# A change to a kernel

A Trainium2 kernel in Tile. Each change is traced through the code before it is run; then its result is given, and at the end why.

## The inputs

From the reference program:

~~~python
kernel_name = 'mk_conv_attn_hybrid_d4_conv_nchw128_9806b4'
~~~

The reference program's inputs, by name, type and shape:

~~~text
x: float32 [4, 128, 64, 64]
L0_conv_w_value: float32 [128, 128]
L0_conv_b_value: float32 [128]
L0_conv_w_off: float32 [128, 256]
L0_conv_b_off: float32 [256]
L0_conv_w_out: float32 [128, 128]
L0_conv_b_out: float32 [128]
L0_conv_bn_gamma: float32 [128]
L0_conv_bn_beta: float32 [128]
L0_conv_bn_mean: float32 [128]
L0_conv_bn_var: float32 [128]
L1_conv_lin1_w: float32 [128, 128]
L1_conv_lin1_b: float32 [128]
L1_conv_dw_w: float32 [128, 1, 3, 3]
L1_conv_dw_b: float32 [128]
L1_conv_fc_in_w: float32 [128, 32]
L1_conv_mam_in_w: float32 [2, 32, 257]
L1_conv_mam_conv_w: float32 [2, 192, 4]
L1_conv_mam_conv_b: float32 [2, 192]
L1_conv_mam_dt_bias: float32 [2, 1]
L1_conv_mam_A_log: float32 [2, 1]
L1_conv_mam_D: float32 [2, 1]
L1_conv_mam_norm_w: float32 [2, 64]
L1_conv_mam_out_w: float32 [2, 64, 32]
L1_conv_fc_out_w: float32 [32, 128]
L1_conv_bn_g: float32 [128]
L1_conv_bn_b: float32 [128]
L1_conv_conv4_w: float32 [128, 128]
L1_conv_conv4_b: float32 [128]
L2_attn_theta_attn: float32 [8]
L2_attn_phi_ffn: float32 [8]
L2_attn_w1: float32 [2048, 8]
L2_attn_b1: float32 [2048]
L2_attn_w2: float32 [128, 2048]
L2_attn_b2: float32 [128]
L2_attn_gamma1: float32 [128]
L2_attn_beta1: float32 [128]
L2_attn_gamma2: float32 [128]
L2_attn_beta2: float32 [128]
L2_ffn_router_w: float32 [128, 8]
L2_ffn_router_b: float32 [8]
L2_ffn_expert_w: float32 [8, 128, 128]
L2_ffn_expert_b: float32 [8, 128]
L3_attn_W1: float32 [256, 16]
L3_attn_b1: float32 [16]
L3_attn_w2: float32 [16, 1]
L3_attn_b2: float32 [1]
L3_ffn_router_w: float32 [128, 8]
L3_ffn_router_b: float32 [8]
L3_ffn_expert_w: float32 [8, 128, 128]
L3_ffn_expert_b: float32 [8, 128]
~~~

## The kernel

This version passes the check below. Parts that the changes do not touch are left out, as marked.

~~~python
from contextlib import ExitStack
import concourse.bass as bass
import concourse.tile as tile
from concourse import mybir
from concourse.masks import make_identity
from concourse._compat import with_exitstack
F32 = mybir.dt.float32
I32 = mybir.dt.int32
AF = mybir.ActivationFunctionType
ALU = mybir.AluOpType
AX = mybir.AxisListType
PSUM = bass.MemoryType.PSUM
DRAM = bass.MemoryType.DRAM
P = 128
NB = 4
HW = 64
L = HW * HW
NT = L // P
WP = HW + 2
NQ = 4352
PADC = WP * (WP + 1)
G, KP, CG = 8, 9, 16
GK = G * KP
NE = 8
FF = 2048
NFC = FF // P
DI = 64
MAGIC = 12582912.0
TWO_PI_HI = 6.28125
TWO_PI_LO = 0.0019353071795864769
INV_TWO_PI = 0.15915494309189535
HALF_PI = 1.5707963267948966
COLS = [
    ("bn0_g", 1), ("bn0_b", 1), ("bn0_m", 1), ("bn0_v", 1), ("b_out", 1),
    ("lin1_b", 1), ("dw_w", 9), ("dw_b", 1), ("bn_g", 1), ("bn_b", 1),
    ("conv4_b", 1), ("norm_w", 1), ("cb_B", 1), ("cb_C", 1),
    ("ffn_b1", NFC), ("ffn_b2", 1), ("att_b1", 1),
]
ROWS = [
    ("b_value", P), ("b_off", G * 27), ("tm_bias", 2 * 192), ("dt_bias", 2),
    ("A_log", 2), ("D", 2), ("theta", 8), ("phi", 8), ("gamma1", P),
    ("beta1", P), ("gamma2", P), ("beta2", P), ("router_b2", NE),
    ("router_b3", NE), ("att_b2", 1),
]
def _places(fields):
    at, out = 0, {}
    for name, n in fields:
        out[name] = slice(at, at + n)
        at += n
# ... lines 50 to 55 stand in the diff
            self.tc, self.engine = tc, engine
        def __getattr__(self, name):
            op = getattr(self.engine, name)
            return lambda *args, **kwargs: self.tc.keep_in_program_order(op(*args, **kwargs))
    def __init__(self, tc):
        for name in ("tensor", "vector", "scalar", "gpsimd"):
            setattr(self, name, self.Engine(tc, getattr(tc.nc, name)))
class Kernel:
    def __init__(self, ctx, tc, ins, out):
        self.tc, self.nc, self.ins, self.out = tc, tc.nc, ins, out
        nc = self.nc
        self.const = ctx.enter_context(tc.tile_pool(name="const", bufs=1))
        self.X = self.const.tile([P, NB * L], F32, name="X")
        self.cols = self.const.tile([P, NCOLS], F32, name="cols")
        self.rows = self.const.tile([P, NROWS], F32, name="rows")
        nc.scalar.dma_start(self.cols, ins["cols"])
        nc.scalar.dma_start(self.rows, ins["rows"].partition_broadcast(P))
        self.ident = self.const.tile([P, P], F32, name="ident")
        make_identity(nc, self.ident)
        self.ones = self.const.tile([P, P], F32, name="ones")
        nc.vector.memset(self.ones, 1.0)
        self.eps5 = self.const.tile([P, 1], F32, name="eps5")
        nc.vector.memset(self.eps5, 1e-5)
        self.halfpi = self.const.tile([P, 1], F32, name="halfpi")
        nc.vector.memset(self.halfpi, HALF_PI)
    def col(self, name):
        return self.cols[:, COL[name]]
    def row(self, name):
        return self.rows[:, ROW[name]]
    def load(self, pool, name, shape, view=None, eng=None):
        t = pool.tile(shape, F32, name=f"w_{name}")
        (eng or self.nc.scalar).dma_start(t, self.ins[name] if view is None else view)
        return t
    def layer0(self):
        tc, nc, X = self.tc, self.nc, self.X
        R, R2 = 1, 2
        W, W2 = 2 * R + 3, 2 * R2 + 3
        E = R2 + 1
        NR = HW // 2
        TG = 4
        NQS = NR // TG
        NO = 27
        M = TG * G
        TW = HW + 2 * E
        NWO = P + NO * G
        with ExitStack() as outer:
            fp = outer.enter_context(tc.tile_pool(name="d0x", bufs=1))
            over = fp.tile([1, 1], I32, name="over")
            with ExitStack() as ctx:
                cp = ctx.enter_context(tc.tile_pool(name="d0c", bufs=1))
                sm = ctx.enter_context(tc.tile_pool(name="d0s", bufs=3))
                vp = ctx.enter_context(tc.tile_pool(name="d0v", bufs=1))
                wp = ctx.enter_context(tc.tile_pool(name="d0w", bufs=1))
                qp = ctx.enter_context(tc.tile_pool(name="d0q", bufs=2))
                dram = ctx.enter_context(tc.tile_pool(name="d0d", bufs=1, space=DRAM))
                pa = ctx.enter_context(tc.tile_pool(name="d0pa", bufs=2, space=PSUM))
                pp = ctx.enter_context(tc.tile_pool(name="d0pp", bufs=2, space=PSUM))
                pt = ctx.enter_context(tc.tile_pool(name="d0pt", bufs=2, space=PSUM))
                pc = ctx.enter_context(tc.tile_pool(name="d0pc", bufs=1, space=PSUM))
                pr_ = ctx.enter_context(tc.tile_pool(name="d0pr", bufs=1, space=PSUM))
                for n in range(NB):
                    for h in range(2):
                        s = slice(n * L + h * L // 2, n * L + (h + 1) * L // 2)
                        nc.sync.dma_start(X[:, s], self.ins["x"][n][:, h * L // 2:(h + 1) * L // 2])
# ... lines 120 to 127 left out
                nc.vector.tensor_copy(brow[:, 0:P], self.row("b_value"))
                for dst, src, st in ((w, w_off, 32), (brow, self.row("b_off"), 27)):
                    d5 = dst[:, P:].rearrange("p (a x y g) -> p a x y g", a=3, x=3, y=3)
                    s3 = src.rearrange("p (g j) -> p j g", j=st)
                    for a in range(3):
                        for kx in range(3):
                            j0, step = (2 * kx + a, 6) if a < 2 else (18 + kx, 3)
                            nc.vector.tensor_copy(d5[:, a, kx], s3[:, j0:j0 + 2 * step + 1:step, :])
# ... lines 136 to 191 left out
                def statistics(n, nc):
# ... lines 193 to 199 left out
                    pg = pp.tile([P, 512], F32, name="pg", tag="pp")
# ... lines 201 to 207 left out
                    pg2 = pp.tile([P, 512], F32, name="pg2", tag="pp")
# ... lines 209 to 217 left out
                    pb = pp.tile([P, 512], F32, name="pb", tag="pp")
# ... lines 219 to 224 left out
                for _ in statistics(0, nc):
# ... lines 226 to 232 left out
                def columns(n, q):
                    return slice(n * NR + TG * q, n * NR + TG * (q + 1))
                def tents(om, m, r):
                    D = 2 * r + 1
# ... lines 237 to 239 left out
                    for d in range(-r, r + 1):
                        if abs(d) == r:
                            k = R2 + r - 1
                            nc.scalar.activation(tent[:, d + r, :], o, AF.Relu, bias=shift[:, k:k + 1],
                                                 scale=float(d // r))
                        else:
                            nc.scalar.activation(ab, o, AF.Abs, bias=shift[:, d + R2:d + R2 + 1])
                            nc.scalar.activation(tent[:, d + r, :], ab, AF.Relu, bias=self.ones[:, 0:1],
                                                 scale=-1.0)
                    return tent
                def weights(om, tent, wt, m, r):
                    D = 2 * r + 1
                    N = 2 * r + 3
# ... lines 253 to 256 left out
                    Q = wp.tile([P, D, N, C], F32, name=f"Q{r}", tag="Q")
# ... lines 258 to 265 left out
                    product(Q[:, :, D:N, :], 2, D - 2, D)
# ... lines 267 to 291 left out
                def project(a, k):
# ... lines 293 to 298 left out
                    ps = pp.tile([P, 512], F32, name="psp", tag="pp")
# ... lines 300 to 358 left out
                def exceptions(n):
# ... lines 360 to 377 left out
                    for _ in weights(ocf, tents(ocf, G, R2), wt, G, R2):
# ... lines 379 to 412 left out
                products, wts, read = {}, {}, {}
# ... lines 414 to 417 left out
                def multiply(i, s):
# ... lines 419 to 424 left out
                    products[s] = pr
# ... lines 426 to 428 left out
                def accumulate(i, s):
                    if s == 0:
                        sums[i] = pa.tile([P, TG * P], F32, name="acc")
                    for u in range(W):
                        nc.tensor.matmul(sums[i], self.ident, products[s][:, u, :],
                                         start=(s == 0 and u == 0), stop=(s == W - 1 and u == W - 1))
                def cast(i):
                    at_ = wp.tile([P, TG * P], F32, name="at_")
                    for k in range(TG):
                        ks = slice(k * P, (k + 1) * P)
                        nc.scalar.activation(at_[:, ks], sums[i][:, ks], AF.Copy,
                                             scale=fine[:, i * TG + k:i * TG + k + 1])
# ... lines 441 to 455 left out
                def finish(i, oT):
# ... lines 457 to 460 left out
                    nc.scalar.activation(sl, pO, AF.Silu, bias=bbi, scale=bsc)
                    return sl
                def settle(i, sl):
# ... lines 464 to 472 left out
                before = []
                for r in range(-4, LAST_R + 1):
# ... lines 475 to 499 left out
                    def gathering():
                        for a in before:
                            rank(a)
                        for a in before:
# ... lines 504 to 506 left out
                    for k in range(W):
# ... lines 508 to 522 left out
                        if stat is not None:
                            next(stat, None)
                        if r > 0:
                            if k == 0:
                                for a in before:
# ... lines 528 to 530 left out
                                held = None
                            if k == 2:
                                ohc = [onehot(*which(a), "ohc") for a in before]
                            if k == W - 1:
                                for a, oh in zip(before, ohc):
                                    collect(a, oh)
                        if k == 1:
                            if at_ is not None:
                                turn(r - 1, at_)
                        if r > 0:
                            if held is not None:
                                settle(held[0], finish(*held))
                                held = None
                            if k > 0 and left:
                                i, oh = left.pop(0)
                                held = i, spread(i, oh)
                        if k == TG - 1 and nxt is not None and nxt < NB * NQS:
# ... lines 548 to 555 left out
                        if extra is not None:
                            next(extra, None)
                    before = ahead
# ... lines 559 to 567 left out
                pm = pp.tile([P, 512], F32, name="pm", tag="pp")
# ... lines 569 to 575 left out
    def layer0_gather(self):
        tc, nc, X = self.tc, self.nc, self.X
        for n in range(NB):
            for h in range(2):
                s = slice(n * L + h * L // 2, n * L + (h + 1) * L // 2)
                nc.sync.dma_start(X[:, s], self.ins["x"][n][:, h * L // 2:(h + 1) * L // 2])
        with ExitStack() as ctx:
            cp = ctx.enter_context(tc.tile_pool(name="l0c", bufs=1))
            sm = ctx.enter_context(tc.tile_pool(name="l0s", bufs=2))
# ... lines 585 to 595 left out
            b_off = self.row("b_off")
# ... lines 597 to 622 left out
            for h in range(2):
                hs = slice(64 * h, 64 * h + 64)
                nc.gpsimd.iota(bi[hs].rearrange("p (a b) -> p a b", b=3), pattern=[[0, 3], [1, 3]],
                               base=-1, channel_multiplier=1)
                nc.gpsimd.iota(byi[hs].rearrange("p t (a b) -> p t a b", b=3),
# ... lines 628 to 637 left out
            TQ = 4
            N = TQ * GK
            for n in range(NB):
# ... lines 641 to 668 left out
                for b in range(NQ // P):
                    ps = pt.tile([P, 4, P], F32, name="ps", tag="pt")
                    for k, off in enumerate((0, 1, WP, WP + 1)):
                        s = b * P + off
                        nc.tensor.matmul(ps[:, k, :], XP[:, s:s + P], w_value, start=True, stop=False)
                        nc.tensor.matmul(ps[:, k, :], valid_at(s), self.row("b_value")[0:1, :],
# ... lines 675 to 683 left out
                for q in range(NT // TQ):
# ... lines 685 to 697 left out
                    sxy = ip.tile([P, 2, N], F32, name="sxy")
# ... lines 699 to 706 left out
                    fi = ip.tile([P, 2, N], I32, name="fi")
                    fl = ip.tile([P, 2, N], F32, name="fl")
                    up = ip.tile([P, 2, N], F32, name="up")
# ... lines 710 to 718 left out
                    idx = ip.tile([P, N], I32, name="idx", bufs=2)
# ... lines 720 to 722 left out
                    w4 = ip.tile([P, N, 4], F32, name="w4", bufs=2)
# ... lines 724 to 732 left out
                    for h in range(TQ // 4):
# ... lines 734 to 755 left out
                        nc.scalar.activation(sl, pO, AF.Silu, bias=bbi, scale=bsc)
# ... lines 757 to 759 left out
    def layer1(self):
# ... lines 761 to 763 left out
        NG = 8
        GS = NT // NG
        with ExitStack() as ctx:
# ... lines 767 to 772 left out
            pp = ctx.enter_context(tc.tile_pool(name="l1pp", bufs=1, space=PSUM))
# ... lines 774 to 783 left out
            for t, name in ((taps, "taps4"), (out_wT, "out_wT"), (fc_out, "fc_out")):
                nc.scalar.dma_start(t, self.ins[name])
# ... lines 786 to 799 left out
            nc.scalar.activation(nA, self.row("A_log"), AF.Exp)
# ... lines 801 to 804 left out
            CG = pp.tile([P, 2, 512], F32, name="CG")
            YP = pp.tile([P, 2, 512], F32, name="YP")
# ... lines 807 to 815 left out
            def lines(n, b):
# ... lines 817 to 820 left out
                r0, r1 = 8 * b + 1, min(8 * b + 9, HW)
                if b == 0:
                    nc.gpsimd.memset(lp[:, 0, :], 0.0)
                    r0 = 0
# ... lines 825 to 828 left out
                for r, k in ([(0, 1), (1, 8)] if b == 0 else [(r0, r1 - r0)]):
# ... lines 830 to 836 left out
            def conv(n, b, k):
                lp = lps[n, b]
                if k == 0:
                    co = gp.tile([P, 8, HW], F32, name="co")
                    cos[n, b] = co
                    nc.scalar.activation(co, lp[:, 0:8, 0:HW], AF.Copy, scale=dw[:, 0:1])
# ... lines 843 to 846 left out
            def features(n, b):
# ... lines 848 to 853 left out
                for m in range(4):
                    ms = slice(32 * m, 32 * m + 32)
# ... lines 856 to 875 left out
            def take(g, j):
                q = groups[g]
                psv = q.pt
                nc.vector.tensor_tensor(
                    q.tm[:, j, :].rearrange("p (k d e) -> p d k e", k=3, d=2),
                    psv[:, :, 0:192].rearrange("p d (k e) -> p d k e", k=3),
                    self.row("tm_bias").rearrange("p (d k e) -> p d k e", d=2, k=3), ALU.add)
                nc.vector.tensor_tensor(q.u[:, j, :], psv[:, :, 192], self.row("dt_bias"), ALU.add)
# ... lines 884 to 905 left out
            def lengths(g):
# ... lines 907 to 909 left out
                nc.scalar.activation(e, e, AF.Exp)
                nc.vector.tensor_scalar(w, e, 1.0, None, ALU.add)
                nc.scalar.activation(lg, w, AF.Ln)
# ... lines 913 to 931 left out
            def sums(g):
# ... lines 933 to 939 left out
                q.cs = small("cs")
                q.tot, q.wd = small("tot"), small("wd")
                nc.vector.tensor_copy(q.cs, ps[:, 0:8].rearrange("p (d j) -> p j d", d=2))
                nc.vector.tensor_copy(q.tot, ps[:, 8:16].rearrange("p (j d) -> p j d", d=2))
                nc.vector.tensor_sub(q.wd, q.tot, q.cs)
            def decays(g):
# ... lines 946 to 948 left out
                nc.scalar.activation(q.ecs, q.cs, AF.Exp)
                nc.scalar.activation(q.wd, q.wd, AF.Exp)
                for dr in range(2):
                    hs = slice(64 * dr, 64 * dr + 64)
                    nc.scalar.activation(q.et[hs, :], q.tot[hs, :, dr], AF.Exp)
# ... lines 954 to 962 left out
            def skips(g):
                q = groups[g]
                xv = q.tm[:, :, 0:128].rearrange("p j (d e) -> p j d e", d=2)
                for dr in range(2):
                    nc.scalar.activation(xv[:, :, dr, :], xv[:, :, dr, :], AF.Copy,
                                         scale=self.row("D")[:, dr:dr + 1])
            def masks(g):
                q = groups[g]
                q.lm = gp.tile([P, 2, GS, P], F32, name="lm")
                for dr in range(2):
# ... lines 973 to 975 left out
                    nc.scalar.activation(q.lm[:, dr].rearrange("p j t -> p (j t)"), ps, AF.Exp)
# ... lines 977 to 980 left out
            def block(q, dr, j):
                b = j if dr == 0 else GS - 1 - j
                return q.C[64 * dr:64 * dr + 64, b * P:(b + 1) * P]
            def pairs(g, j):
                q = groups[g]
                for dr in range(2):
                    nc.tensor.matmul(CG[:, dr, j * P:(j + 1) * P], q.B[64 * dr:64 * dr + 64, j * P:(j + 1) * P],
                                     block(q, dr, j), start=True, stop=True)
            state, weighted, outs = {}, {}, {}
            def weigh(g, j):
# ... lines 991 to 996 left out
            def update(g, j):
# ... lines 998 to 1006 left out
                for dr in range(2):
                    nc.tensor.matmul(YP[:, dr, c:c + 64], block(q, dr, j), state[0][64 * dr:64 * dr + 64, :],
# ... lines 1009 to 1032 left out
            def behind(n, p):
# ... lines 1034 to 1045 left out
                nc.scalar.activation(ss, ss, AF.Ln, bias=self.eps5, scale=1.0 / DI)
                nc.scalar.activation(ss, ss, AF.Exp, scale=-0.5)
# ... lines 1048 to 1074 left out
            N = NB * NG
# ... lines 1076 to 1078 left out
            for G in range(-AHEAD, N + 1):
                here = 0 <= G < N
                soon = 0 <= G + 1 < N
                later = 0 <= G + 2 < N
                first = 0 <= G + 3 < N
                now = divmod(G + AHEAD, NG) if G + AHEAD < N else None
                nxt = divmod(G + AHEAD + 1, NG) if G + AHEAD + 1 < N else None
                last = divmod(G + AHEAD - 1, NG) if 0 <= G + AHEAD - 1 < N else None
# ... lines 1087 to 1091 left out
                for j in range(GS):
# ... lines 1093 to 1099 left out
                    if last is not None and j == 0:
                        co = cos[last]
                        nc.scalar.activation(co, co, AF.Silu, bias=self.col("dw_b"))
                    if j == 0 and (later or soon or last is not None):
                        nc.scalar.preload_act_table_set("natural_log_exp_and_others")
                    if now is not None and j == 0:
                        conv(*now, 0)
                    if here:
# ... lines 1108 to 1112 left out
                        elif soon:
                            pairs(G + 1, 0)
                        weigh(G, j)
                    if 0 <= G - 1 < N and j == 0:
# ... lines 1117 to 1119 left out
                    if first:
# ... lines 1121 to 1134 left out
                    if now is not None:
                        for k in ((1, 2), (3, 4), (5, 6), (7, 8))[j]:
                            conv(*now, k)
                    if first:
                        take(G + 3, j)
                    if nxt is not None and j == 1:
                        lines(*nxt)
                    if last is not None and j == 2:
# ... lines 1143 to 1145 left out
                    for b in list(backs):
                        if next(b, b) is b:
                            backs.remove(b)
            for b in backs:
                for _ in b:
# ... lines 1151 to 1166 left out
            def gate(k):
                ks = slice(k * 512, (k + 1) * 512)
# ... lines 1169 to 1190 left out
    def flip(self):
        tc, nc, X = self.tc, self.nc, self.X
        with ExitStack() as ctx:
            sp = ctx.enter_context(tc.tile_pool(name="flip", bufs=3))
            pp = ctx.enter_context(tc.tile_pool(name="flipp", bufs=4, space=PSUM))
            for k in range(NB * 8):
                ps = pp.tile([P, 512], F32, name="psf")
# ... lines 1198 to 1206 left out
    def ln_stats(self, pool, t, g, tag=""):
# ... lines 1208 to 1220 left out
        nc.scalar.activation(rstd, rstd, AF.Sqrt, bias=self.eps5, scale=1.0 / P)
# ... lines 1222 to 1228 left out
    def ln_scalar(self, pool, dst, t, g):
# ... lines 1230 to 1233 left out
        for k in range(g):
            nc.scalar.activation(dst[:, k, :], t[:, k, :], AF.Identity, bias=nmr[:, k:k + 1],
                                 scale=rstd[:, k:k + 1])
    def cos(self, pool, dst, src, shape, name):
# ... lines 1238 to 1244 left out
        nc.scalar.activation(dst, dst, AF.Sin, bias=self.halfpi, scale=-1.0)
    def layer2(self):
# ... lines 1247 to 1249 left out
        with ExitStack() as ctx:
            cp = ctx.enter_context(tc.tile_pool(name="l2c", bufs=1))
            ap = ctx.enter_context(tc.tile_pool(name="l2a", bufs=2))
            sm = ctx.enter_context(tc.tile_pool(name="l2s", bufs=3))
# ... lines 1254 to 1260 left out
            w1v = self.ins["ffn_w1T"].rearrange("q (m k f) -> q m k f", k=NK, f=P)
# ... lines 1262 to 1269 left out
            self.cos(cp, cphi, self.row("phi"), [P, 8], "cphi")
            def bcast(name):
                return self.row(name).unsqueeze(1).to_broadcast([P, GT, P])
            def attend(g):
# ... lines 1274 to 1277 left out
                nc.gpsimd.tensor_tensor(c, u.rearrange("p t (h q) -> p (t h) q", q=8),
                                        self.row("theta").unsqueeze(1).to_broadcast([P, GT * 16, 8]), ALU.add)
# ... lines 1280 to 1296 left out
            def feed(g, x1, q8):
                for h in range(GT // 4):
# ... lines 1299 to 1305 left out
                    def hidden(m):
                        phs = []
                        for k in range(NK):
                            ks = slice(32 * k, 32 * k + 8)
# ... lines 1310 to 1327 left out
                    for m in range(1, NFC // NK):
                        new = hidden(m)
                        summed(*now)
                        now = new
# ... lines 1332 to 1344 left out
            held = attend(0)
            for g in range(1, NB * NT // GT):
                ahead = attend(g)
                feed(*held)
                held = ahead
            feed(*held)
    def moe(self, layer):
# ... lines 1352 to 1355 left out
        with ExitStack() as ctx:
            cp = ctx.enter_context(tc.tile_pool(name=f"m{layer}c", bufs=1))
            sm = ctx.enter_context(tc.tile_pool(name=f"m{layer}s", bufs=2))
# ... lines 1359 to 1376 left out
            nc.scalar.dma_start(ew[LAST:P, :], self.ins[f"expert_b{layer}"].rearrange("e c -> (e c)").unsqueeze(0))
            nc.scalar.dma_start(rw[LAST:P, :], self.ins["rows"][ROW[f"router_b{layer}"]].unsqueeze(0))
# ... lines 1379 to 1388 left out
            def route(g):
# ... lines 1390 to 1394 left out
                for k in range(GT):
                    nc.scalar.activation(v[:, k, 0:LAST], t[:, k, 0:LAST], AF.Identity,
                                         bias=nmr[:, k:k + 1], scale=rstd[:, k:k + 1])
# ... lines 1398 to 1410 left out
                nc.scalar.activation(pr, pr, AF.Exp)
# ... lines 1412 to 1415 left out
                one = sm.tile(sh, F32, name="one")
                mx = sm.tile([P, 2, GT], F32, name="mx")
                rk = sm.tile([P, GT], F32, name="rk")
                for k in range(2):
                    nc.vector.tensor_reduce(mx[:, k, :], pr, AX.X, ALU.max)
                    nc.vector.tensor_tensor(one, pr, across(mx[:, k, :]), ALU.is_equal)
                    nc.vector.tensor_tensor(one, one, rank.unsqueeze(1).to_broadcast(sh), ALU.mult)
                    nc.vector.tensor_reduce(rk, one, AX.X, ALU.max)
                    nc.vector.tensor_tensor(one, one, across(rk), ALU.is_equal)
                    if k == 0:
                        nc.vector.scalar_tensor_tensor(pr, one, -2.0, pr, ALU.mult, ALU.add)
                        nc.vector.tensor_tensor(gate, one, across(mx[:, 0, :]), ALU.mult)
                    else:
                        nc.vector.tensor_tensor(one, one, across(mx[:, 1, :]), ALU.mult)
                        nc.vector.tensor_add(gate, gate, one)
                nc.vector.tensor_add(m, mx[:, 0, :], mx[:, 1, :])
                nc.vector.reciprocal(m, m)
                nc.vector.tensor_tensor(gate, gate, across(m), ALU.mult)
                return g, vT, gate
            def experts(g, vT, gate):
                for k in range(GT):
                    tk = T[:, g * GT + k, :]
                    pex = pe.tile([P, NE, P], F32, name="pex")
                    for h in range(2):
                        nc.tensor.matmul(pex[:, 4 * h:4 * h + 4, :], vT[:, k, :],
                                         ew[:, 512 * h:512 * (h + 1)], start=True, stop=True)
                    x = xp.tile([P, NE, P], F32, name="x", bufs=4)
                    nc.vector.tensor_tensor(x, pex, gate[:, k, :].unsqueeze(2).to_broadcast([P, NE, P]), ALU.mult)
                    if k % 4 == 3:
                        y = xp.tile([P, P], F32, name="y")
                        nc.vector.tensor_reduce(y, x.rearrange("p e c -> p c e"), AX.X, ALU.add)
                        nc.gpsimd.tensor_tensor(tk, tk, y, ALU.add)
                    else:
                        for w in (4, 2, 1):
                            nc.gpsimd.tensor_tensor(x[:, 0:w, :], x[:, 0:w, :], x[:, w:2 * w, :], ALU.add)
                        nc.gpsimd.tensor_tensor(tk, tk, x[:, 0, :], ALU.add)
            held = route(0)
            for g in range(1, NB * NT // GT):
                ahead = route(g)
                experts(*held)
                held = ahead
            experts(*held)
    def attention(self):
        tc, nc = self.tc, self.nc
        T = self.X.rearrange("p (t c) -> p t c", c=P)
        LAST = P - 1
        SETS = ((slice(0, 64), 0, 6), (slice(64, 96), 6, 11), (slice(96, 128), 11, 16))
        LIMIT = 4.0e8
        with ExitStack() as outer:
            dram = outer.enter_context(tc.tile_pool(name="a3d", bufs=1, space=DRAM))
            fp = outer.enter_context(tc.tile_pool(name="a3x", bufs=1))
            kept = dram.tile([P, NB * L], F32, name="kept")
            for n in range(NB):
                nc.sync.dma_start(kept[:, n * L:(n + 1) * L], self.X[:, n * L:(n + 1) * L])
            over = fp.tile([1, 1], I32, name="over")
            with ExitStack() as ctx:
                cp = ctx.enter_context(tc.tile_pool(name="r3c", bufs=1))
# ... lines 1473 to 1478 stand in the diff
                w1g = self.load(cp, "att_w1g", [P, P], view=self.ins["att_w1g"][:, 0, :])
                w2z = self.load(cp, "att_w2z", [P, 56])
                keep = cp.tile([P, P], F32, name="keep")
                nc.gpsimd.memset(keep, 1.0)
                nc.gpsimd.affine_select(out=keep, in_=keep, compare_op=ALU.is_gt, fill=0.0, base=0,
                                        pattern=[[1, P]], channel_multiplier=-1)
                wf = cp.tile([P, P], F32, name="wf")
                wg = cp.tile([P, P], F32, name="wg")
                cw = cp.tile([P, 1], F32, name="cw")
                sb = cp.tile([P, 1], F32, name="sb")
                with tc.tile_pool(name="r3m", bufs=1) as mp:
                    pi = mp.tile([P, 6], I32, name="pi")
                    bits = mp.tile([P, 6], F32, name="bits")
                    nc.gpsimd.iota(pi, pattern=[[0, 6]], base=0, channel_multiplier=1)
                    for k in range(6):
                        nc.vector.tensor_scalar(pi[:, k:k + 1], pi[:, k:k + 1], k, 1,
                                                ALU.arith_shift_right, ALU.bitwise_and)
                    nc.vector.tensor_copy(bits, pi)
                    has = mp.tile([P, 2, 16], F32, name="has")
                    nc.vector.memset(has, 0.0)
                    for hs, a0, a1 in SETS:
                        nc.vector.tensor_copy(has[hs, 0, a0:a1], bits[hs, 0:a1 - a0])
                        nc.vector.tensor_scalar(has[hs, 1, a0:a1], bits[hs, 0:a1 - a0], -1.0, 1.0,
                                                ALU.mult, ALU.add)
                    last = mp.tile([P, P], F32, name="last")
                    nc.vector.tensor_copy(last, self.ident[:, LAST:P].to_broadcast([P, P]))
                    wd = mp.tile([P, 2, 16], F32, name="wd")
                    ps = aux("psl")
                    for k, w in enumerate((w1f, w1g)):
                        nc.tensor.matmul(ps[:, k * 16:(k + 1) * 16], last, w[:, 0:16], start=True, stop=True)
                        nc.vector.tensor_sub(wd[:, k, :], w[:, 0:16], ps[:, k * 16:(k + 1) * 16])
                    sel = mp.tile([16, 4, P], F32, name="sel")
                    ps = aux("psk")
                    for k in range(4):
                        src = has[:, k, :] if k < 2 else wd[:, k - 2, :]
                        nc.tensor.transpose(ps[0:16, k * P:(k + 1) * P], src, self.ident)
                    nc.vector.tensor_copy(sel.rearrange("p k c -> p (k c)"), ps[0:16, :])
                    bl = mp.tile([16, P], F32, name="bl")
                    nc.vector.memset(bl, 0.0)
                    nc.vector.tensor_copy(bl[:, LAST:P], self.col("att_b1")[0:16, :])
                    nc.vector.tensor_add(sel[:, 3, :], sel[:, 3, :], bl)
                    w2 = w2z[0:16, 24:25]
                    ps = aux("psw")
                    nc.tensor.matmul(ps[:, 0:P], sel[:, 2, :], sel[:, 0, :], start=True, stop=True)
                    nc.tensor.matmul(ps[:, P:2 * P], sel[:, 3, :], sel[:, 0, :], start=True, stop=True)
                    nc.tensor.matmul(ps[:, 2 * P:2 * P + 1], sel[:, 1, :], w2, start=True, stop=True)
                    nc.vector.tensor_copy(wf, ps[:, 0:P])
                    nc.vector.tensor_copy(wg, ps[:, P:2 * P])
                    nc.vector.tensor_copy(cw, ps[:, 2 * P:2 * P + 1])
                    ps = aux("psb")
                    nc.tensor.matmul(ps[:, 0:1], self.ones[0:16, :], w2, start=True, stop=True)
                    nc.vector.tensor_add(sb, ps[:, 0:1], self.row("att_b2"))
                bp = ctx.enter_context(tc.tile_pool(name="r3b", bufs=1))
                sp = ctx.enter_context(tc.tile_pool(name="r3t", bufs=1))
                sm = ctx.enter_context(tc.tile_pool(name="r3s", bufs=2))
                rp = ctx.enter_context(tc.tile_pool(name="r3r", bufs=1))
                ep = ctx.enter_context(tc.tile_pool(name="r3e", bufs=3))
                stats = []
                for q in range(NB * NT // 8):
                    stats.append(self.ln_stats(sp, T[:, 8 * q:8 * q + 8, :], 8, q))
                tc.keep_in_program_order(nc.scalar.preload_act_table_set("natural_log_exp_and_others"))
                top = cp.tile([P, NB * 8, 2], F32, name="top")
                vs = [cp.tile([P, 4, P], F32, name=f"v_{q}") for q in range(8)]
                for v in vs:
                    nc.gpsimd.memset(v[:, :, LAST:P], 1.0)
                nc = InOrder(tc)
                pieces = {}
                def prepare(n, q):
                    v = vs[q]
                    for k in range(4):
                        t = n * NT + 4 * q + k
                        mean, rstd = stats[t // 8]
                        nc.vector.tensor_scalar(v[:, k, 0:LAST], T[:, t, 0:LAST], mean[:, t % 8:t % 8 + 1],
                                                rstd[:, t % 8:t % 8 + 1], ALU.subtract, ALU.mult)
                    yield
                    pd = aux("psx")
                    for k in range(4):
                        nc.tensor.transpose(pd[:, k * P:(k + 1) * P], v[:, k, :], self.ident)
                    vT = rp.tile([P, 512], F32, name="vT", bufs=1)
                    nc.vector.tensor_copy(vT, pd)
                    yield
                    out = {"v": v}
                    for k, (to, m) in enumerate((("F", wf), ("G", wg))):
                        ps = aux("psy")
                        nc.tensor.matmul(ps, m, vT, start=True, stop=True)
                        t = bp.tile([P, 512], F32, name=f"{to}_{q}")
                        nc.scalar.activation(t, ps, AF.Exp, scale=2.0)
                        out[to] = t
                        yield
                        nc.vector.tensor_reduce(top[:, 8 * n + q, k:k + 1], t, AX.X, ALU.max)
                    w = bp.tile([P, 512], F32, name=f"N_{q}")
                    nc.gpsimd.tensor_scalar(w, t, cw, None, ALU.mult)
# ... lines 1571 to 1599 stand in the diff
                    if jt >= 4 * ib:
                        ds = slice(lo * P, (lo + 1) * P)
                        nc.vector.tensor_mul(e[:, ds], e[:, ds], keep)
                    return n, ib, jt, cs, e
                acc = [None]
                def weigh(n, ib, jt, cs, e):
                    if jt == 0:
                        acc[0] = pp.tile([P, 512], F32, name="acc")
                    a = acc[0]
                    nc.tensor.matmul(a[:, cs], pieces[n, jt // 4]["v"][:, jt % 4, :], e[:, cs],
                                     start=(jt == 0), stop=(jt == 4 * ib + 3), skip_group_check=True)
                    if jt < 4 * ib + 3:
                        return
                    aT = ep.tile([P, 512], F32, name="aT", bufs=1)
                    nc.vector.tensor_copy(aT, a)
                    return n, ib, aT
                def settle(n, ib, aT):
                    z = aux("z")
                    for s in range(4):
                        nc.tensor.transpose(z[:, s * P:(s + 1) * P], aT[:, s * P:(s + 1) * P], self.ident)
                    z = z.rearrange("p (s c) -> p s c", c=P)
                    den = sm.tile([P, 4], F32, name="den")
                    nc.vector.tensor_scalar(den, z[:, :, LAST], 1e-10, None, ALU.add)
                    nc.vector.reciprocal(den, den)
                    zl = sm.tile([P, 4], F32, name="zl")
                    nc.vector.tensor_reduce(zl, z[:, :, 0:LAST], AX.X, ALU.add)
                    nc.vector.tensor_mul(zl, zl, den)
                    t0 = n * NT + 4 * ib
                    for s in range(4):
                        tt = T[:, t0 + s, 0:LAST]
                        nc.vector.scalar_tensor_tensor(tt, z[:, s, 0:LAST], den[:, s:s + 1], tt, ALU.mult, ALU.add)
                    tl = T[:, t0:t0 + 4, LAST]
                    nc.vector.tensor_sub(tl, tl, zl)
# ... lines 1633 to 1642 stand in the diff
                    ahead, left = (prepare(*order[k + 1]), PARTS) if k + 1 < len(order) else (None, 0)
# ... lines 1644 to 1650 stand in the diff
                for k in range(len(stages)):
                    step(None)
                nc = self.nc
                m = cp.tile([P, 1], F32, name="m")
                nc.vector.tensor_reduce(m, top.rearrange("p a b -> p (a b)"), AX.X, ALU.max)
                ps = aux("psm")
                nc.tensor.transpose(ps[0:1, 0:P], m, self.ident)
                mm = cp.tile([1, 1], F32, name="mm")
                nc.vector.tensor_reduce(mm, ps[0:1, 0:P], AX.X, ALU.max)
                nc.vector.tensor_scalar(mm, mm, LIMIT, -1.0, ALU.is_le, ALU.mult)
                nc.vector.tensor_scalar(over, mm, 1.0, None, ALU.add)
            flag = nc.values_load(over, skip_runtime_bounds_check_because="0 or 1, and only compared")
            with tc.If(flag > 0):
                for n in range(NB):
                    nc.sync.dma_start(self.X[:, n * L:(n + 1) * L], kept[:, n * L:(n + 1) * L])
                self.attention_tanh()
    def attention_tanh(self):
        tc, nc = self.tc, self.nc
        T = self.X.rearrange("p (t c) -> p t c", c=P)
        with ExitStack() as ctx:
            cp = ctx.enter_context(tc.tile_pool(name="a3c", bufs=1))
            bp = ctx.enter_context(tc.tile_pool(name="a3b", bufs=1))
            sm = ctx.enter_context(tc.tile_pool(name="a3s", bufs=2))
            hp = ctx.enter_context(tc.tile_pool(name="a3h", bufs=6))
            ep = ctx.enter_context(tc.tile_pool(name="a3e", bufs=3))
            pm = ctx.enter_context(tc.tile_pool(name="a3pm", bufs=1, space=PSUM))
            ps_ = ctx.enter_context(tc.tile_pool(name="a3ps", bufs=3, space=PSUM))
            po = ctx.enter_context(tc.tile_pool(name="a3po", bufs=1, space=PSUM))
            w1f = self.load(cp, "att_w1f", [P, P])
            w1g = self.load(cp, "att_w1g", [P, 8, P])
            w2z = self.load(cp, "att_w2z", [P, 56])
            keep = cp.tile([P, P], F32, name="keep")
            nc.gpsimd.memset(keep, 1.0)
            nc.gpsimd.affine_select(out=keep, in_=keep, compare_op=ALU.is_gt, fill=0.0, base=0,
                                    pattern=[[1, P]], channel_multiplier=-1)
            for n in range(NB):
                tn = T[:, n * NT:(n + 1) * NT, :]
                v1 = bp.tile([P, NT, P + 1], F32, name="v1")
                nc.gpsimd.memset(v1[:, :, P:P + 1], 1.0)
                vT = bp.tile([P, L], F32, name="vT")
                for q in range(4):
                    qs = slice(8 * q, 8 * q + 8)
                    self.ln(sm, v1[:, qs, 0:P], tn[:, qs, :], 8)
                for q in range(8):
                    ps = pm.tile([P, 512], F32, name="psx", tag="psx")
                    for k in range(4):
                        nc.tensor.transpose(ps[:, k * P:(k + 1) * P], v1[:, 4 * q + k, 0:P], self.ident)
                    nc.scalar.copy(vT[:, q * 512:(q + 1) * 512], ps)
                fr = bp.tile([P, L], F32, name="fr")
                for q in range(8):
                    ps = pm.tile([P, 512], F32, name="psx", tag="psx")
                    nc.tensor.matmul(ps, w1f, vT[:, q * 512:(q + 1) * 512], start=True, stop=True)
                    nc.vector.tensor_copy(fr[:, q * 512:(q + 1) * 512], ps)
                gb = bp.tile([P, L // 8], F32, name="gb")
                ps = pm.tile([P, 512], F32, name="psx", tag="psx")
# ... lines 1706 to 1709 left out
                for ib in range(8):
                    acc = [po.tile([P, 512], F32, name=f"acc{s}") for s in range(4)]
                    def weigh(jt, lo, e):
                        for s in range(lo, 4):
                            nc.tensor.matmul(acc[s][:, 0:P + 1], e[:, s * P:(s + 1) * P], v1[:, jt, :],
                                             start=(jt == 0), stop=(jt == 4 * ib + s))
                    held = None
                    for jt in range(4 * ib + 4):
                        lo = max(0, jt - 4 * ib)
                        cs = slice(lo * P, 512)
                        sc = ps_.tile([P, 512], F32, name="sc")
                        for r in range(4):
                            for c in range(4):
                                m = 16 * jt + 4 * c + r
                                th = hp.tile([P, 512], F32, name="th")
                                nc.scalar.activation(th[:, cs], fr[:, ib * 512 + lo * P:(ib + 1) * 512],
                                                     AF.Tanh, bias=gb[:, m:m + 1])
                                nc.tensor.matmul(sc[32 * c:32 * c + 32, cs], w2z[:, 24 - 8 * r:56 - 8 * r],
                                                 th[:, cs], start=(r == 0), stop=(r == 3))
                        if held is not None:
                            weigh(*held)
                        e = ep.tile([P, 512], F32, name="e")
                        nc.scalar.activation(e[:, cs], sc[:, cs], AF.Exp, bias=self.row("att_b2"))
                        if jt >= 4 * ib:
                            ds = slice(lo * P, (lo + 1) * P)
                            nc.vector.tensor_mul(e[:, ds], e[:, ds], keep)
                        held = (jt, lo, e)
                    weigh(*held)
                    for s in range(4):
                        den = sm.tile([P, 1], F32, name="den")
                        nc.vector.tensor_scalar(den, acc[s][:, P:P + 1], 1e-10, None, ALU.add)
                        nc.vector.reciprocal(den, den)
                        tt = tn[:, 4 * ib + s, :]
                        nc.vector.scalar_tensor_tensor(tt, acc[s][:, 0:P], den, tt, ALU.mult, ALU.add)
@with_exitstack
def tile_conv_attn_hybrid(ctx: ExitStack, tc: tile.TileContext, ins: dict, out: bass.AP):
    k = Kernel(ctx, tc, ins, out)
# ... lines 1747 to 1753 left out
def _lay_out(np, i):
# ... lines 1755 to 1769 left out
    a["rows"] = np.concatenate([np.reshape(r, -1) for r in (
# ... lines 1771 to 1806 left out
def kernel(**inputs):
# ... lines 1808 to 1811 left out
    arrays, ins = {}, {}
    for name, a in _lay_out(_np, inputs).items():
        arrays[f"in_{name}_dram"] = a
        ins[name] = nc.dram_tensor(f"in_{name}_dram", a.shape, mybir.dt.from_np(a.dtype), kind="ExternalInput").ap()
    out = nc.dram_tensor("out_0_dram", (NB, P, L), F32, kind="ExternalOutput").ap()
    with tile.TileContext(nc) as tc:
        tile_conv_attn_hybrid(tc, ins, out)
    r = _run(nc, [arrays], core_ids=[0])
    return r.results[0]["out_0_dram"].reshape(NB, P, HW, HW)
~~~

## The check

Each version is built for the chip and then run in the instruction-level simulator with its race detector on. The run must end, and the outputs must be finite and agree with the reference within bounds. A version can fail by a data race, a semaphore race, a deadlock, NaN or inf, wrong values, a read of memory that it has not written, or a refusal by the build. The simulator fills memory that was never written with NaN and refuses most reads of bytes that still belong to an earlier tile. Tile gives a tile its slot at its first write; tiles of one tag take their slots in the order in which the code first writes them, while other ready work may be reordered; a deadlock over slots is found when the kernel is built. The race detector takes semaphore waits and drains, with what follows from them, as order. Queue order serves between TensorE's matmuls and transposes, except in the row-tile case below; on another engine it does not order a compute instruction's write after an earlier compute instruction's read, whatever the distance. It also counts as data races, when nothing orders them, two engines on one PSUM bank and 32-partition quadrant, reads included; two matmuls from different row tiles of one tiling mode into one bank and quadrant; and two Pool instructions in which different Q7 cores both read or both write the same 16 partitions, the cores being counted from each operand's start partition. A wait on an engine's compute instruction covers its earlier compute instructions. Most reads of SBUF or PSUM bytes last written under another tensor's name are refused, padding included.

## Change 1, to the kernel above

~~~diff
--- before.py
+++ after.py
@@ -50,6 +50,7 @@
     return out, at
 COL, NCOLS = _places(COLS)
 ROW, NROWS = _places(ROWS)
+ENDED = mybir.DependencyInfo(mybir.DependencyClass.Sync, mybir.DependencyReason.DATA)
 class InOrder:
     class Engine:
         def __init__(self, tc, engine):
@@ -1473,6 +1474,8 @@
                 pp = ctx.enter_context(tc.tile_pool(name="r3p", bufs=1, space=PSUM))
                 def three(name, tag):
                     return pp.tile([P, 3, 512], F32, name=name, tag=tag)
+                def two(name):
+                    return pp.tile([P, 2, 512], F32, name=name, tag="num")
                 def aux(name):
                     return pp.tile([P, 512], F32, name=name, tag="aux")
                 w1f = self.load(cp, "att_w1f", [P, P])
@@ -1571,29 +1574,50 @@
                     out["N"] = w
                     pieces[n, q] = out
                     yield
-                def fractions(n, ib, jt):
-                    lo = max(0, jt - 4 * ib)
-                    cs = slice(lo * P, 512)
-                    f, g = pieces[n, ib], pieces[n, jt // 4]
-                    jr = slice(jt % 4 * P, (jt % 4 + 1) * P)
-                    den = three("den", "den")
-                    for k, (hs, _, _) in enumerate(SETS):
-                        nc.tensor.matmul(den[:, k, cs], g["G"][hs, jr], f["F"][hs, cs],
-                                         start=True, stop=True)
-                    r = rp.tile([P, 3, 512], F32, name="r", bufs=3)
-                    nc.scalar.activation(r[:, :, cs], den[:, :, cs], AF.Ln)
-                    nc.scalar.activation(r[:, :, cs], r[:, :, cs], AF.Exp, scale=-1.0)
-                    return n, ib, jt, lo, cs, jr, f, g, r
-                def rest(n, ib, jt, lo, cs, jr, f, g, r):
-                    num = three("num", "num")
-                    for k, (hs, _, _) in enumerate(SETS):
-                        nc.tensor.matmul(num[:, k, cs], g["N"][hs, jr], f["F"][hs, cs],
-                                         start=True, stop=True)
-                    nc.vector.tensor_mul(r[:, :, cs], r[:, :, cs], num[:, :, cs])
-                    q = ep.tile([P, 512], F32, name="q", bufs=3)
-                    nc.gpsimd.tensor_tensor(q[:, cs], r[:, 0, cs], r[:, 1, cs], ALU.add)
-                    nc.gpsimd.tensor_tensor(q[:, cs], q[:, cs], r[:, 2, cs], ALU.add)
-                    return n, ib, jt, lo, cs, q
+                def products(block, before):
+                    den = num = None
+                    if block is not None:
+                        n, ib, jt = block
+                        lo = max(0, jt - 4 * ib)
+                        den = slice(lo * P, 512), pieces[n, ib]["F"], pieces[n, jt // 4]["G"], \
+                            slice(jt % 4 * P, (jt % 4 + 1) * P), three("den", "den")
+                    if before is not None:
+                        n0, ib0, jt0, lo0, cs0, r0 = before
+                        num = cs0, pieces[n0, ib0]["F"], pieces[n0, jt0 // 4]["N"], \
+                            slice(jt0 % 4 * P, (jt0 % 4 + 1) * P), (pp.tile([P, 512], F32, name="num0"), two("num"))
+                    def bank(x, k):
+                        if x is den:
+                            return x[4][:, k, x[0]]
+                        return x[4][0][:, x[0]] if k == 0 else x[4][1][:, k - 1, x[0]]
+                    lead = {}
+                    for first, x, k, row in (
+                            (True, den, 0, 0), (True, num, 0, 32), (True, den, 1, 64), (True, den, 2, 96),
+                            (False, num, 1, 64), (False, num, 2, 96), (False, num, 0, 0), (False, den, 0, 32)):
+                        if x is None:
+                            continue
+                        rows = slice(row, row + 32)
+                        op = nc.tensor.matmul(bank(x, k), x[2][rows, x[3]], x[1][rows, x[0]],
+                                              start=first or k > 0, stop=not first or k > 0,
+                                              skip_group_check=True)
+                        if k == 0 and first:
+                            lead[id(x)] = op.ins.name
+                        elif k == 0:
+                            tc.add_manual_dep(op.ins, lead[id(x)], ENDED, reason="one bank, other rows")
+                    held = out = None
+                    if den is not None:
+                        cs, p = den[0], den[4]
+                        r = rp.tile([P, 3, 512], F32, name="r", bufs=3)
+                        nc.scalar.activation(r[:, :, cs], p[:, :, cs], AF.Ln)
+                        nc.scalar.activation(r[:, :, cs], r[:, :, cs], AF.Exp, scale=-1.0)
+                        held = n, ib, jt, lo, cs, r
+                    if num is not None:
+                        nc.vector.tensor_mul(r0[:, 0, cs0], r0[:, 0, cs0], bank(num, 0))
+                        nc.vector.tensor_mul(r0[:, 1:3, cs0], r0[:, 1:3, cs0], num[4][1][:, :, cs0])
+                        q = ep.tile([P, 512], F32, name="q", bufs=3)
+                        nc.gpsimd.tensor_tensor(q[:, cs0], r0[:, 0, cs0], r0[:, 1, cs0], ALU.add)
+                        nc.gpsimd.tensor_tensor(q[:, cs0], q[:, cs0], r0[:, 2, cs0], ALU.add)
+                        out = n0, ib0, jt0, lo0, cs0, q
+                    return held, out
                 def power(n, ib, jt, lo, cs, q):
                     e = ep.tile([P, 512], F32, name="e")
                     nc.scalar.activation(e[:, cs], q[:, cs], AF.Exp, scale=-2.0, bias=sb)
@@ -1633,10 +1657,11 @@
                 order = [(n, q) for n in range(NB) for q in range(8)]
                 for _ in prepare(*order[0]):
                     pass
-                stages = [rest, lambda *a: a, power, weigh, settle]
+                stages = [products, lambda *a: a, power, weigh, settle]
                 held = [None] * len(stages)
-                def step(new):
-                    for k in range(len(stages)):
+                def step(block):
+                    held[0], new = products(block, held[0])
+                    for k in range(1, len(stages)):
                         new, held[k] = (stages[k](*held[k]) if held[k] is not None else None), new
                 PARTS = 5
                 for k, (n, ib) in enumerate(order):
@@ -1644,7 +1669,7 @@
                     rounds = 4 * ib + 4
                     first = 4 + len(stages) if ib == 7 else 0
                     for jt in range(rounds):
-                        step(fractions(n, ib, jt))
+                        step((n, ib, jt))
                         while jt >= first and left > PARTS * (rounds - 1 - jt) // (rounds - first):
                             next(ahead)
                             left -= 1
~~~

### Trace

1. The hunks in order.
- Hunk 1 adds `ENDED`, a dependency of class `Sync`.
- Hunk 2 adds `two(name)`: PSUM tile [P, 2, 512], tag "num", pool `r3p` (`bufs=1`).
- Hunk 3 merges `fractions` and `rest` into `products`. It allocates `three("den", "den")`, a new [P, 512] PSUM tile `num0` and `two("num")`. Set 0 (rows 0:64) becomes two 32-row matmuls into one bank, joined by `add_manual_dep`. The VectorE multiply is split in two.
- Hunk 4 makes `step` call `products(block, held[0])` and run stages 1 to 4.
- Hunk 5 passes `(n, ib, jt)` to `step`.

2. PSUM space. Before: den 3 banks, num 3, aux 1, acc 1, total 8. After: den 3, `num0` 1, tag "num" 2, aux 1, acc 1, total 8, which is 16384 bytes of 16384 per partition. `three` is now called only with tag "den" in the printed lines, so tag "num" is sized by `two` at 4096 bytes. The pool fits exactly. SBUF tiles `r` and `q` keep shape and `bufs=3`.

3. Pipeline timing. Old step t: `fractions(t)` ran, then `rest` on block t−1, whose result went to `held[1]`. New step t: `products` does den of block t and num of block t−1, stores `held[0]`, and `new` goes to `held[1]`. The delay is equal. Block t leaves `products` at t+1, is stored in `held[1]`, passes the identity stage at t+2, `power` at t+3, `weigh` at t+4, `settle` at t+5. Five `step(None)` calls drain the last block, `len(stages)` still being 5. The tuple `out = n0, ib0, jt0, lo0, cs0, q` matches the arguments of `power`.

4. The matmul list with both operands present, as (target, rows, start, stop), from `start=first or k > 0, stop=not first or k > 0`:
- 1: den bank 0, rows 0:32, start, no stop
- 2: `num0`, rows 32:64, start, no stop
- 3: den bank 1, rows 64:96, start and stop
- 4: den bank 2, rows 96:128, start and stop
- 5: num[0], rows 64:96, start and stop
- 6: num[1], rows 96:128, start and stop
- 7: `num0`, rows 0:32, no start, stop
- 8: den bank 0, rows 32:64, no start, stop

Against `SETS`: set 0 covers 0:64 for den (1, 8) and num (2, 7); set 1 is 64:96, set 2 is 96:128. `bank(num, 1)` is `x[4][1][:, 0, cs]` and `bank(num, 2)` is `[:, 1, cs]`, which line up with `r0[:, 1:3, cs0]`. Shapes for n=0, ib=1, jt=6: lo=2, cs=256:512, jr=256:384, stationary [32, 128], moving [32, 256], output [128, 256]. Both operands start on the same partition, one of 0, 32, 64, 96.

5. Can a start clear the written-bits between the halves of a group? The Trainium skill, "PSUM — Partial Sum Buffer", states that a first matmul clears bits only in the bank holding its output. Entries 2 to 6 target other banks than den bank 0, and entries 3 to 6 other banks than `num0`. Entries 7 and 8 use the same columns `x[0]` as their leads, so they add onto set bits.

6. Do two row tiles meet in one bank unordered? Within a call the pairs are (1, 8) on den bank 0, rows 0 and 32, and (2, 7) on `num0`, rows 32 and 0. The Trainium skill, "PSUM — Partial Sum Buffer", warns that different row tiles may not access one bank together and that software must synchronise them. The code does so: `tc.add_manual_dep(op.ins, lead[id(x)], ENDED, reason="one bank, other rows")`. `lead` is filled at entries 1 and 2 and keyed by `id(x)`; den and num are distinct live tuples. Which direction does the edge run? The documented form passes an instruction and then a name, and the builder's convention is not printed. The only natural use here attaches a wait to the later instruction on the named lead; the opposite edge would contradict the write order on the same tile and the program order of `InOrder`. With class `Sync` the edge is a semaphore wait, which the detector counts as order. This is the least visible point of the change.

7. Across calls. Entry 8 of step t (rows 32) and entry 1 of step t+1 (rows 0) share den bank 0. The tag has one slot, so the new den tile waits for the release of the old one, which follows `activation(r, p, AF.Ln)`, which in turn waits for entry 8. Likewise entry 2 of t+1 waits for `tensor_mul(r0[:, 0, cs0], ..., bank(num, 0))`, which waited for entry 7. Banks den 1, den 2, num[0], num[1] get one matmul per tile and are chained through their readers the same way.

8. Edge trips. First step, (0, 0, 0): `before` is None, so num entries are skipped; entries 1, 3, 4, 8 run and `out` is None. First `step(None)`: den is None, `x is den` is false for the num tuple, entries 2, 5, 6, 7 run, `held[0]` becomes None. The remaining four calls allocate nothing and return (None, None).

9. Slot deadlock? TensorE order at step t needs den(t−1) released by Ln(t−1), `num0`(t−1) and num(t−1) released by the multiplies of step t−1. All were written earlier in the code and depend only on earlier instructions. The wait of entry 7 is on entry 2 and that of entry 8 on entry 1, both earlier on the queue. Tile `r`(t) takes the slot of `r`(t−3), last read by GpSimd in step t−2. Tile `q` of block t−1 is read by `power` at t+2; `q` of block t+2 is written at t+3, after that read. No cycle forms.

10. Reads of `pieces`. `pieces[n0, jt0 // 4]["N"]` and `["F"]` are looked up one step after the den matmuls, the same step as `rest` before. At a change of image, `first = 4 + 5 = 9` is unchanged, so `F_0`, `G_0`, `N_0` of the next image are written no earlier than jt=9 of ib=7, after the last use of `G_0` (den at jt=3) and of `N_0` (num at jt=4).

11. Readers. Ln reads all three den banks at `cs`, each written at `cs`. Each multiply has one PSUM input. VectorE reads num banks while ScalarE reads den banks; the banks are disjoint. The two multiplies touch disjoint parts of `r0`, and GpSimd reads only SBUF after both.

12. Weighing. Space, written-bits, indices, slots and drain all close. The riskiest new accesses are entries 7 and 8, second row tiles into `num0` and den bank 0, closed by the `add_manual_dep(..., ENDED, ...)` line. The residual risk is that this edge is not lowered to a TensorE semaphore wait, giving a bank race, or is refused. The forecast is a pass.

Verdict before the run: it passes the check (chance of passing: 77 in 100).

### Result

The version failed with a data race.

~~~text
PsumBankConflict: PSUM bank conflict (core 0): PE WRITE(den_52446) and the earlier PE WRITE(den_52446) both use PSUM bank 1, partitions 0-31, and nothing orders them: the earlier instruction is PE instruction #5320 and engine PE is only synchronized with PE instructions through #5319. PSUM collision: two Tensor Engine matmuls from different row tiles (stationary operands at SBUF partitions 0 and 32, tiling mode 32x128) write the same PSUM bank quadrant (partitions 0-127 and 0-127) without ordering. The PE array runs different row tiles of one tiling mode concurrently; on trn2 this is NRT error 1004 (PSUM_COLLISION) at 4 or more fp32 columns per matmul and silently wrong sums at 1-2 columns.
Prior Instruction I-52447 :  PE Matmult wait:S[Activation_49]>=2348 out=[dt.float32@den_52446_set:[[1536, 128], [1, 512]]] in=[dt.float32@F_0_52436_set:[[512, 32], [1, 512]], dt.float32@G_0_52441_set:[[512, 32], [1, 128]]] start_tensor_calc=True stop_tensor_calc=False tile_size=(32, 128) tile_position=(0, 0) 
Current Instruction I-52450 :  PE Matmult out=[dt.float32@den_52446_set:[[1536, 128], [1, 512]]] in=[dt.float32@F_0_52436_set+16384:[[512, 32], [1, 512]], dt.float32@G_0_52441_set+16384:[[512, 32], [1, 128]]] start_tensor_calc=False stop_tensor_calc=True tile_size=(32, 128) tile_position=(32, 0)  update:S[PE_49]+=4
~~~

## Why change 1 failed

Another version passed the same check. Against the failing version:

~~~diff
--- before.py
+++ after.py
@@ -59,7 +59,7 @@
             op = getattr(self.engine, name)
             return lambda *args, **kwargs: self.tc.keep_in_program_order(op(*args, **kwargs))
     def __init__(self, tc):
-        for name in ("tensor", "vector", "scalar", "gpsimd"):
+        for name in ("tensor", "vector", "scalar", "gpsimd", "sync"):
             setattr(self, name, self.Engine(tc, getattr(tc.nc, name)))
 class Kernel:
     def __init__(self, ctx, tc, ins, out):
@@ -1590,6 +1590,7 @@
                             return x[4][:, k, x[0]]
                         return x[4][0][:, x[0]] if k == 0 else x[4][1][:, k - 1, x[0]]
                     lead = {}
+                    between = None
                     for first, x, k, row in (
                             (True, den, 0, 0), (True, num, 0, 32), (True, den, 1, 64), (True, den, 2, 96),
                             (False, num, 1, 64), (False, num, 2, 96), (False, num, 0, 0), (False, den, 0, 32)):
@@ -1602,7 +1603,11 @@
                         if k == 0 and first:
                             lead[id(x)] = op.ins.name
                         elif k == 0:
-                            tc.add_manual_dep(op.ins, lead[id(x)], ENDED, reason="one bank, other rows")
+                            if between is None:
+                                between = nc.sync.nop()
+                                for name in lead.values():
+                                    tc.add_manual_dep(between.ins, name, ENDED, reason="one bank, other rows")
+                            tc.add_manual_dep(op.ins, between.ins.name, ENDED, reason="one bank, other rows")
                     held = out = None
                     if den is not None:
                         cs, p = den[0], den[4]
~~~

The pair is entries 1 and 8 of the first call, `products((0, 0, 0), None)`. With num None only four matmuls issue. I-52447 starts `den[:, 0]` from rows 0:32. I-52450 adds rows 32:64 (offset 16384 = 32 × 512) into the same bank. The only guard is `tc.add_manual_dep(op.ins, lead[id(x)], ENDED, ...)`, an edge from TensorE to TensorE. The message shows that it produced no semaphore wait: I-52450 has no wait, I-52447 has no increment, and the only PE increment printed is I-52450's `S[PE_49]+=4`, a count that fits all four. Only queue order remains.

The rule comes from the check and the message: queue order does not serve across row tiles of one tiling mode that write one PSUM bank and quadrant. The Trainium skill, "PSUM — Partial Sum Buffer", agrees. It reports error 1004 from 4 fp32 columns up, and these matmuls write 512, so a chip would be exposed too (not run). The earlier kernel was safe because set 0 was a single 64-row matmul into its bank.

The repair routes the edge through `between = nc.sync.nop()`. The nop depends on each lead, and each second half depends on the nop, so both edges cross engines. Adding `"sync"` to `InOrder` makes `nc.sync` exist there. The detector accepted this as order and the check passed, though the lowered waits are not printed. It also covers the `num0` pair, which had the same guard and was never reached.

The trace in hindsight. Step 6 named the right pair, (1, 8), and closed it with "With class `Sync` the edge is a semaphore wait, which the detector counts as order." That was assumed from the class name. The step tested the direction of the edge, which the repair's use of the same argument order supports. It never asked on which engines the two ends sit.

The printed loop shows both `op.ins` and `lead[id(x)]` coming from the same `nc.tensor.matmul` call. Tile gives two TensorE instructions queue order only, and no instruction of another engine stands between the halves. Step 7 closed the cross-call pairs through the Ln and the multiply, on other engines; that link is what the pairs inside a call lack. Step 8 ran the failing trip, entries 1, 3, 4, 8, without reopening the question. Step 9 repeated the false premise in "The wait of entry 7 is on entry 2 and that of entry 8 on entry 1": the message shows no wait on entry 8, and entry 7 had the same guard. Step 12 called entries 7 and 8 "closed by" that line, which they were not; it listed this failure as residual risk and ranked it below a pass. The counts in steps 2 to 5 and 10 and the slot counts in step 9 hold, and no second fault was named.

To carry over. To carry over, when a change splits one accumulation into matmuls from different row tiles of one tiling mode into one PSUM bank, check that the order between them rests on a semaphore wait (here, through an instruction of another engine) or an explicit drain. A manual dependency with both ends on TensorE gave no semaphore wait here, despite class `Sync`.
